# A change to a kernel

A Trainium2 kernel in raw Bass. Each change is traced through the code before it is run; then its result is given, and at the end why.

## The inputs

From the reference program:

~~~python
kernel_name = 'mk_gnn_preln_d4_gnn_r32_7fdc14'
~~~

The reference program's inputs, by name, type and shape:

~~~text
x: float32 [3125, 128]
src: int32 [53125]
dst: int32 [53125]
edge_type_8: int32 [53125]
edge_weight: float32 [53125]
L0_gnn_W1: float32 [128, 128]
L0_gnn_W2: float32 [128, 128]
L0_gnn_a_s: float32 [128]
L0_gnn_a_t: float32 [128]
L1_gnn_weight: float32 [4, 128, 128]
L1_gnn_w_comp: float32 [8, 4]
L1_gnn_root_weight: float32 [128, 128]
L1_gnn_bias: float32 [128]
L2_gnn_W1: float32 [128, 128]
L2_gnn_b1: float32 [128]
L2_gnn_g1: float32 [128]
L2_gnn_be1: float32 [128]
L2_gnn_W2: float32 [128, 128]
L2_gnn_b2: float32 [128]
L2_gnn_g2: float32 [128]
L2_gnn_be2: float32 [128]
L3_gnn_Wq1: float32 [128, 128]
L3_gnn_bq1: float32 [128]
L3_gnn_Wk1: float32 [128, 128]
L3_gnn_bk1: float32 [128]
L3_gnn_Wv1: float32 [128, 128]
L3_gnn_bv1: float32 [128]
L3_gnn_We1: float32 [1, 128]
L3_gnn_Ws1: float32 [128, 128]
L3_gnn_bs1: float32 [128]
L3_gnn_Wq2: float32 [128, 128]
L3_gnn_bq2: float32 [128]
L3_gnn_Wk2: float32 [128, 128]
L3_gnn_bk2: float32 [128]
L3_gnn_Wv2: float32 [128, 128]
L3_gnn_bv2: float32 [128]
L3_gnn_We2: float32 [1, 128]
L3_gnn_Ws2: float32 [128, 128]
L3_gnn_bs2: float32 [128]
~~~

## The kernel

This version passes the check below. Parts that the changes do not touch are left out, as marked.

~~~python
import concourse.bass as bass
from concourse import mybir
from contextlib import ExitStack
class Tally:
    def __init__(self, sem):
        self.sem, self.n, self.at = sem, 0, None
    def enter(self, i, per):
        self.at = (i, per, self.n)
    def leave(self, trips):
        _, per, start = self.at
        self.n, self.at = start + per * trips, None
    def leave_iteration(self):
        assert self.n - self.at[2] == self.at[1], (self.n - self.at[2], self.at[1])
    def step(self, instruction):
        instruction.then_inc(self.sem, 1)
        self.n += 1
        return self.value()
    def value(self):
        return self.n if self.at is None else self.at[0] * self.at[1] + self.n
def gnn_stack_kernel(nc, A, out):
    f32, bf16, i32, u32 = mybir.dt.float32, mybir.dt.bfloat16, mybir.dt.int32, mybir.dt.uint32
    ALU, ACT, AX = mybir.AluOpType, mybir.ActivationFunctionType, mybir.AxisListType
    ds = bass.ds
    N, D = A["x"].shape
    E = A["src"].shape[0]
    P = 128
    TPG, GPC = 4, 8
    TPC = TPG * GPC
    NCH = -(-E // (P * TPC))
    T = NCH * TPC
    EP = T * P
    NB = 2 * -(-(N + P) // (2 * P))
    NP = NB * P
    NPAIR = NB // 2
    NG = NCH * GPC
    FREE = GPC
    ONE = 2
    HEADS, HD = 4, D // 4
    NREL, NBASE = A["L1_gnn_w_comp"].shape
    BIG = 1e30
    EPS = 1e-5
    LASTROWS = N - (N // P) * P
    FULLB = N // P
    assert NCH * TPC * P - E < P and TPC * HEADS == P
    ctx = ExitStack()
    with ctx:
        ctx.enter_context(nc.allow_non_contiguous_dma(reason="columns of a few vectors, and one value for each window"))
        def sb(name, shape, dt=f32):
            return ctx.enter_context(nc.sbuf_tensor(name, shape, dt))
        def sem(name):
            return ctx.enter_context(nc.semaphore(name))
        def dram(name, shape, dt=f32):
            return nc.dram_tensor(name, shape, dt).ap()
        dpad = dram("dst_padded", (EP + 2,), i32)
# ... lines 55 to 64 left out
        numT = sb("sums_transposed", [P, NP])
        extT = sb("extra_sums_transposed", [8, NP])
# ... lines 67 to 79 left out
        bpen = sb("end_penalty_reversed", [P, NCH, P], bf16)
        prefF = sb("start_seen_penalty", [P, NCH, P], bf16)
        prefB = sb("end_ahead_penalty", [P, NCH, P], bf16)
        penF_row = sb("tile_penalty_forward", [1, NCH, HEADS, TPC + 1], bf16)
        penB_row = sb("tile_penalty_backward_reversed", [1, NCH, HEADS, TPC], bf16)
        cont_row = sb("chunk_continues", [1, NCH])
        baseI = sb("window_base", [1, NCH * GPC], i32)
        nbI = sb("shared_node", [1, NCH], i32)
        Sb = sb("edge_node_onehot", [P, GPC, TPG, P])
        prod = sb("query_key_products", [P, 2, TPG * D])
        msg = sb("messages", [P, 2, TPG, D])
        STa = sb("window_distance", [P, 2, TPG * P], bf16)
        ST = sb("node_edge_onehot", [P, 2, TPG * P])
        drow_sb = sb("dst_in_window_row", [P, 2, (GPC // 2) * TPG * P], bf16)
        qwin = sb("query_window", [P, GPC, 132])
        alpha = sb("scores", [P, HEADS, TPC])
        alphax = sb("scan_scores", [P, HEADS, TPC])
        qwe = sb("query_edge_term", [P, HEADS, TPC])
        am = sb("scores_below_max", [P, HEADS, TPC])
        pe8 = sb("edge_factors", [P, 8, TPC])
        Fs = sb("forward_max", [P, P])
        Bs = sb("backward_max", [P, P])
# ... lines 102 to 104 left out
        SF = sb("tile_forward_max", [1, HEADS, TPC + 1])
# ... lines 106 to 142 left out
        ones_f = sb("ones", [P, P])
        headmask = sb("head_mask", [P, HEADS])
        sel_deg = sb("degree_row_selector", [8, P])
        done_mark = sb("done_mark", [1, 1])
        sbrow = sb("tile_backward_row", [1, P])
        wcomp = sb("relation_coefficients", [P, NREL * NBASE])
        blk2 = sb("transposed_block_next", [P, 2, P])
        ring4 = ring[:].rearrange("p (t w) -> p t w", w=2 * D)
        stage = Sb[:].rearrange("p g t j -> p (g t j)")
        stage2 = [stage[:, 0:1024], stage[:, 1024:2048]]
        hdT = vbuf[:, 0:NP]
        dinvT = ring[:, TPC * D:TPC * D + NP]
        W1nat, W2nat, g1nat, g2nat = (prod[:, 0, m * D:(m + 1) * D] for m in range(4))
        basisW = prod[:, 1, :].rearrange("p (b d) -> p b d", d=D)
        wqT = ST[:, 0, 0:2 * P].rearrange("p (q d) -> p q d", d=P)
        iota_i = numblk[:, 0, :].bitcast(i32)
        dst3 = [ring[:, j * NCH * P:(j + 1) * NCH * P].rearrange("q (c p) -> q c p", p=P) for j in range(3)]
        base_col = ring[0:TPC, 3 * NCH * P:3 * NCH * P + NCH]
        penB_in = ring[0:1, 3 * NCH * P + P:3 * NCH * P + P + NCH * P // 2].bitcast(bf16).rearrange("q (c h t) -> q c h t", h=HEADS, t=TPC)
        src_in = vbuf[0:TPC, 0:NCH * P].rearrange("q (c p) -> q c p", p=P)
        type_in = vbuf[0:TPC, NCH * P:2 * NCH * P].rearrange("q (c p) -> q c p", p=P)
        ew_in = numT[0:TPC, 0:NCH * P].rearrange("q (c p) -> q c p", p=P)
        dst_rel = numT[0:TPC, NCH * P:2 * NCH * P].rearrange("q (c p) -> q c p", p=P)
        drow_out = msg[0:TPC].rearrange("p a t d -> p (a t d)").bitcast(bf16)[:, 0:NCH * P].rearrange("q (c p) -> q c p", p=P)
        wx = hT[:].rearrange("p (b d) -> p b d", d=D)
        QX = [ctx.enter_context(nc.psum_tensor(f"QX{i}", [P, TPG, 256], f32)) for i in range(2)]
        NU = [ctx.enter_context(nc.psum_tensor(f"NU{i}", [P, 512], f32)) for i in range(2)]
        MID = ctx.enter_context(nc.psum_tensor("MID", [P, 512], f32))
        MTB = ctx.enter_context(nc.psum_tensor("MTB", [P, 512], f32))
        QXf = [q[:].rearrange("p t w -> p (t w)") for q in QX]
        names = """consts_ready edges_zeroed edges_loaded dst_copied pads_stored dst_loaded x_zeroed x_loaded
            weights_in1 weights_in2 lanes_ready lanesT_ready lanesT_used drow_stored pen_stored pen_loaded idx_ready
            wT_ready wT_used wmul_ready prep_done src_ready
            dve act_own pool_own
            idx_copied slot_taken k_used v_kept rows_used
            drow_in0 drow_in1 st_ready expand_done prod_done qwe_kept
# ... lines 179 to 182 left out
            blk_copied fin_psum fin_used ext_psum ext_used deg_psum deg_sqrt deg_used fin_ready x_ready
            gsum_psum gsum_ready gsq_ready gcn_done h4_row h4_psum h4_block out_stored0 out_stored1 xo_ready
            numT_ready den_ready hT_all deg_ready""".split()
        S = {n: sem(n) for n in names}
        gathered = [sem(f"gathered{g}") for g in range(GPC)]
        qwin_in = [sem(f"qwin_in{g}") for g in range(GPC)]
        NDL = 16 * (3 * HEADS + TPG + 2)
        STORES = [2, 1, 1, 1, 2, 2]
        NWEIGHTS = 6 + 2 * 10 + 4 + 6
        PER = {False: 8, True: 14}
        SBASE = [0, 4 * NG, 5 * NG, NG, 2 * NG, 3 * NG]
        STB = [16 + 16 * NPAIR * sum(STORES[:n + 1]) for n in range(6)]
        block = ctx.enter_context(nc.Block())
        ATT = [dict(k=0, H=1, table=att0_d, width=132, win=q0_d, ww=4, v0=0),
               dict(k=1, H=HEADS, table=kv_d, width=2 * D, win=q_d, ww=132, v0=D),
               dict(k=2, H=HEADS, table=kv_d, width=2 * D, win=q_d, ww=132, v0=D)]
        LIN = [dict(k=0, table=rel_d, idx=relI), dict(k=1, table=gcn_d, idx=srcI), dict(k=2, table=gcn_d, idx=srcI)]
        ORDER = ["att0", "lin0", "lin1", "lin2", "att1", "att2"]
# ... lines 201 to 203 left out
        def _(sp):
# ... lines 205 to 213 left out
            for name, to in (("src", src_in.bitcast(i32)), ("edge_type_8", type_in.bitcast(i32)), ("edge_weight", ew_in)):
# ... lines 215 to 218 left out
                sp.dma_start(to[rows:rows + 1, NCH - 1, 0:E - full - rows * P],
                             A[name][full + rows * P:E].unsqueeze(0)).then_inc(S["edges_loaded"], 16)
            sp.wait_ge(S["dst_copied"], 16)
            sp.wait_ge(S["pads_stored"], 32)
            for j in range(3):
                v = dpad[j:j + EP].rearrange("(c t p) -> t c p", t=TPC, p=P)
                for h in range(HEADS):
                    sp.dma_start(dst3[j].bitcast(i32)[TPC * h:TPC * h + TPC], v).then_inc(S["dst_loaded"], 16)
            bv = dpad[1:EP + 1].rearrange("(c t p) -> t c p", t=TPC, p=P)
            for r in range(TPG):
                sp.dma_start(base_col.bitcast(i32)[r::TPG, :], bv[::TPG, :, 0]).then_inc(S["dst_loaded"], 16)
            sp.dma_start(baseI[:], dpad[1:EP + 1].rearrange("(g q) -> g q", q=TPG * P)[:, 0].unsqueeze(0)).then_inc(S["dst_loaded"], 16)
            sp.dma_start(nbI[:], dpad[0:EP].rearrange("(c q) -> c q", q=TPC * P)[:, 0].unsqueeze(0)).then_inc(S["dst_loaded"], 16)
            sp.wait_ge(S["lanes_ready"], 1)
            sp.dma_start(drow.rearrange("(c t p) -> t c p", t=TPC, p=P), drow_out).then_inc(S["stored0"], 16)
            sp.wait_ge(S["lanes_ready"], 2)
            sp.dma_start(penrow_d[0].rearrange("c t -> t c"), prefF[0:TPC, :, P - 1]).then_inc(S["stored1"], 16)
            sp.dma_start(penrow_d[1].rearrange("c t -> t c"), prefB[0:TPC, :, 0]).then_inc(S["pen_stored"], 16)
# ... lines 237 to 241 left out
            def store_tables(n, parts):
                with sp.Fori(0, NPAIR) as i:
                    for k in range(2):
                        sp.wait_ge(S["staged"], ONE + 2 * NPAIR * n + 2 * i + k + 1)
                        for m, (table, width, off) in enumerate(parts):
                            ins = sp.dma_start(table[ds((2 * i + k) * P, P), :], stage2[k][:, off:off + width])
                            ins.then_inc(S[f"stored{k}"], 16)
            def attention_inputs(a):
                b = att_base(a)
                with sp.Fori(0, NCH) as c:
                    for g in range(GPC):
                        if g % (GPC // 2) == 0:
                            half = g // (GPC // 2)
                            sp.wait_ge(S["st_ready"], ONE + b + GPC * c)
                            sp.dma_start(drow_sb[:, half, :], drow[ds(c * TPC * P + half * TPC * P // 2, TPC * P // 2)]
                                         .unsqueeze(0).broadcast_to([P, TPC * P // 2])).then_inc(S[f"drow_in{half}"], 16)
                        base = sp.value_load(baseI[0:1, ds(c * GPC + g, 1)], min_val=0, max_val=N)
                        sp.wait_ge(S["expand_done"], ONE + b + GPC * c)
                        sp.dma_start(qwin[:, g, 0:a["ww"]], a["win"][ds(base, P), :]).then_inc(qwin_in[g], 16)
            store_tables(0, [(att0_d, 132, 0), (q0_d, 4, 129)])
            sp.wait_ge(S["stored0"], STB[0])
            sp.wait_ge(S["stored1"], STB[0])
            attention_inputs(ATT[0])
            store_tables(1, [(rel_d.rearrange("(n r) d -> n (r d)", r=NREL), NREL * D, 0)])
            store_tables(2, [(gcn_d, D, 0)])
# ... lines 267 to 277 left out
        def _(pool):
# ... lines 279 to 284 left out
            last.then_inc(S["edges_zeroed"], 1)
            pool.iota(iota_i, [[1, P]], base=0, channel_multiplier=0).then_inc(S["consts_ready"], 1)
            pool.iota(iota_pi[:], [[1, 1]], base=0, channel_multiplier=1).then_inc(S["consts_ready"], 1)
            pool.memset(ones_row[:], 1.0)
            pool.memset(eps_t[:], EPS).then_inc(S["consts_ready"], 1)
# ... lines 290 to 299 left out
            pool.memset(delta_ext0[:], 0.0)
            pool.memset(extT[:], 0.0).then_inc(S["consts_ready"], 1)
            def gathers(n, table, width, idx, free, base):
                pool.wait_ge(S["stored0"], STB[n])
                pool.wait_ge(S["stored1"], STB[n])
                rows = ring[:, 0:TPC * width].rearrange("p (t w) -> p t w", w=width)
                HG = GPC // 2
                def copy_indices(c, half, done):
                    if half:
                        pool.wait_ge(S[free[-1]], base[-1] + FREE + GPC * c)
                        pool.sem_inc(S["slot_taken"], 1)
                    elif done is not None:
                        for g in range(HG):
                            pool.wait_ge(gathered[g], 16 * TPG * (n * NCH + done))
                            pool.sem_inc(S["slot_taken"], 1)
                    pool.tensor_copy(idx_slot[:, HG * TPG * half:HG * TPG * (half + 1)],
                                     idx[:, ds(c * TPC + HG * TPG * half, HG * TPG)]).then_inc(S["idx_copied"], 1)
# ... lines 317 to 345 left out
        def _(act):
# ... lines 347 to 349 left out
            act.wait_ge(S["consts_ready"], 1)
            act.dma_start(dpad[0:1].unsqueeze(0), pads_sb[0:1, 0:1]).then_inc(S["pads_stored"], 16)
            act.dma_start(dpad[E + 1:EP + 2].unsqueeze(0), pads_sb[0:1, 1:EP + 2 - E]).then_inc(S["pads_stored"], 16)
            def load(dst, src):
                act.dma_start(dst, src).then_inc(S["weights_in1"], 16)
# ... lines 355 to 374 left out
            SC = HD ** -0.5
# ... lines 376 to 389 left out
            def deviations(m):
                act.wait_ge(S["stats_ready"], m + 1)
                act.activation(rstd[:], mv[:, :, 1], ACT.Sqrt, bias=eps_t[:]).then_inc(S["sqrt_done"], 1)
            def normed_blocks(i, k, m):
                act.wait_ge(S["hT_psum"], ONE + NB * m + 2 * i)
                act.activation(hrow[:, k, :], xN[:, ds(2 * i + k, 1), :].rearrange("p a d -> p (a d)"), ACT.Relu,
                               bias=nbias[:, ds(2 * i + k, 1)], scale=rstd[:, ds(2 * i + k, 1)]).then_inc(S["h_row"], 1)
            def stage_table(i, k, n):
                act.wait_ge(S["tab_psum"], ONE + NB * n + 2 * i + k + 1)
                act.wait_ge(S[f"stored{k}"], (STB[n - 1] if n else 16) + i * (16 * STORES[n]))
                if n == 0:
                    act.copy(stage2[k][:, 0:132], QXf[k][:, 0:132]).then_inc(S["tab_kept"], 1)
                elif n == 1:
                    act.copy(stage2[k][:, 0:NREL * D], QXf[k][:, 0:NREL * D]).then_inc(S["staged"], 1)
                elif n in (2, 3):
                    act.activation(stage2[k][:, 0:D], QXf[k][:, 0:D], ACT.Copy,
                                   scale=dinvN[:, ds(2 * i + k, 1)]).then_inc(S["staged"], 1)
                else:
                    act.copy(stage2[k][:, 0:388], QXf[k][:, 0:388]).then_inc(S["staged"], 1)
            def norm_tables(m, n):
                deviations(m)
                act.wait_ge(S["norm_ready"], m + 1)
                with act.Fori(0, NPAIR) as i:
                    for k in range(2):
                        normed_blocks(i, k, m)
                    for k in range(2):
                        stage_table(i, k, n)
            def attention(a):
# ... lines 418 to 424 left out
                def targets_and_values(c, g):
                    if g % (GPC // 2) == 0:
                        act.wait_ge(S[f"drow_in{g // (GPC // 2)}"], 16 * cb + 16 * (c + 1))
                    q = g % (GPC // 2) * TPG * P
                    act.wait_ge(S["expand_done"], ONE + b + GPC * c + max(g - 1, 0))
                    own.step(act.activation(STa[:, g % 2, :], drow_sb[:, g // (GPC // 2), q:q + TPG * P], ACT.Abs,
                                            bias=neg_iota_p[:]))
# ... lines 432 to 439 left out
                def edge_terms(c, g):
                    act.wait_ge(S["k_used"], (a["k"] - 1) * (NG + FREE) + FREE + GPC * c + g + 1)
                    act.wait_ge(S["alpha_ready"], ONE + cb + c)
                    act.copy(qwe[:, :, TPG * g:TPG * (g + 1)].rearrange("p h t -> p t h"),
                             QX[g % 2][:, :, D:D + HEADS]).then_inc(S["qwe_kept"], 1)
                def front(c):
                    for g in range(GPC):
                        targets_and_values(c, g)
                        if L3 and g:
                            edge_terms(c, g - 1)
                    if L3:
                        edge_terms(c, GPC - 1)
                def exponentials(c):
                    act.wait_ge(S["am_ready"], ONE + cb + c + 1)
                    act.wait_ge(S["nu_ready"], ONE + b + GPC * c)
                    rws = H if L3 else 2
                    act.activation(pe8[:, 0:rws, :], am[:, 0:rws, :], ACT.Exp).then_inc(S["p_ready"], 1)
                    act.wait_ge(S["fac_psum"], cb + c + 1)
                    act.wait_ge(S["rescaled"], ONE + cb + c)
                    act.activation(facs[:, 0:1], MTB[:, P:P + 1], ACT.Exp)
                    ex = 8 if L3 else 3
                    act.activation(facs[0:ex, 1:2], MTB[0:ex, P + 1:P + 2], ACT.Exp).then_inc(S["fac_ready"], 1)
                front(0)
                with act.Fori(0, NCH - 1) as c:
# ... lines 464 to 469 left out
            def copy_blocks(i, k, f, src):
                b = ds((2 * i + k) * P, P)
                act.wait_ge(S["fin_psum"], ONE + NB * f + 2 * i)
                if f in (1, 3, 4):
                    act.copy(blkT[:, k, :], hT[:, b])
                if f in (3, 4):
                    act.copy(extblk[:, k, :], extT[:, b])
                act.copy(numblk[:, k, :], src[:, b]).then_inc(S["blk_copied"], 1)
# ... lines 478 to 495 left out
            def graph_norm(j):
                act.wait_ge(S["numT_ready"], 3 + j)
                act.activation(vbuf[:, 0:N], numT[:, 0:N], ACT.Identity, accum_out=small[:, 0:1]).then_inc(S["gsum_ready"], 1)
                act.wait_ge(S["gsq_ready"], 2 * j + 1)
                act.activation(vbuf[:, 0:N], numT[:, 0:N], ACT.Square, bias=small[:, 2:3], accum_out=small[:, 3:4]
                               ).then_inc(S["gsum_ready"], 1)
                act.wait_ge(S["gsum_psum"], 2 * j + 2)
                act.activation(small[:, 4:5], MTB[:, 1:2], ACT.Sqrt, bias=eps_t[:], scale=1.0 / (N * D)).then_inc(S["sqrt_done"], 1)
                act.wait_ge(S["gsq_ready"], 2 * j + 2)
                act.activation(hT[:], numT[:], ACT.Relu, bias=small[:, 7:8], scale=small[:, 6:7]).then_inc(S["hT_all"], 1)
            graph_norm(0)
            act.wait_ge(S["hT_all"], 1)
# ... lines 508 to 532 left out
        def _(dve):
# ... lines 534 to 536 left out
            def then(ins):
                dve.wait_ge(d.sem, d.step(ins))
            def tt(o, x, y, op):
                return dve.tensor_tensor(o, x, y, op)
# ... lines 541 to 551 left out
            dve.wait_ge(S["edges_loaded"], 16 * 9)
            dve.tensor_copy(src_in, src_in.bitcast(i32)).then_inc(S["src_ready"], 1)
            dve.tensor_copy(type_in, type_in.bitcast(i32)).then_inc(S["src_ready"], 1)
            dve.wait_ge(S["weights_in1"], 16 * NWEIGHTS)
            for q in range(2):
                dve.tensor_scalar(WeH8[q][:, 4:8], headmask[:], wecol[:, q:q + 1], None, ALU.mult).then_inc(S["we_ready"], 1)
            dve.wait_ge(S["dst_loaded"], NDL)
            i3 = [x.bitcast(i32) for x in dst3]
            then(tt(dst_rel, i3[1][0:TPC], base_col.bitcast(i32).unsqueeze(2).broadcast_to([TPC, NCH, P]), ALU.subtract))
# ... lines 561 to 575 left out
            dve.tensor_copy(dstP[:], NU[0][:, 0:T])
            dve.tensor_copy(startP[:], NU[1][:, 0:T]).then_inc(S["idx_ready"], 2)
            dve.memset(numT[:], 0.0).then_inc(S["zeroed"], 1)
            dve.wait_ge(S["pen_loaded"], 16 * 2 * HEADS)
            then(dve.tensor_copy(penB_row[:].rearrange("q c h t -> q (c h) t")[:, :, ::-1],
# ... lines 581 to 584 left out
            def norm_stats(m):
                for b in range(NB):
                    last = dve.bn_stats(stats[:, b, :], xN[:, b, :])
                then(last)
                for b in range(NB):
                    last = dve.bn_aggr(mv[:, b, :], stats[:, b, :])
                last.then_inc(S["stats_ready"], 1)
                dve.wait_ge(S["sqrt_done"], m + 1 + (2 if m == 3 else 0))
                then(dve.reciprocal(rstd[:], rstd[:]))
                dve.scalar_tensor_tensor(nbias[:], mv[:, :, 0], -1.0, rstd[:], ALU.mult, ALU.mult).then_inc(S["norm_ready"], 1)
            def transposed_block(i, k, m, n, to):
                dve.wait_ge(S["hT_psum"], ONE + NB * m + 2 * i + k + 1)
                if n:
                    dve.tensor_copy(hT[:, ds((2 * i + k) * P, P)], NU[k][:, 256:384])
                dve.wait_ge(S["tab_psum"], ONE + NB * n + 2 * i)
                dve.tensor_copy(to[:, k, :], NU[k][:, 256:384]).then_inc(S["hT_block"], 1)
            def norm_tables(m, n):
                norm_stats(m)
                with dve.Fori(0, NPAIR) as i:
                    for k in range(2):
                        transposed_block(i, k, m, n, blkT)
                    if n == 0:
                        for k in range(2):
                            dve.wait_ge(S["tab_kept"], 2 * i + k + 1)
                            dve.tensor_copy(wx[:, ds(2 * i + k, 1), :].rearrange("p a d -> p (a d)"), QXf[k][:, 0:D])
                            tt(stage2[k][:, 132:133], stage2[k][:, 130:131], stage2[k][:, 131:132], ALU.max
                               ).then_inc(S["staged"], 1)
            def attention(a):
                b, cb, H = att_base(a), a["k"] * NCH, a["H"]
                L3 = a["k"] > 0
                LN = P
# ... lines 616 to 627 left out
                def products(c, g):
                    dve.wait_ge(S["expand_done"], ONE + b + GPC * c + g + 1)
                    dve.wait_ge(gathered[g], gb + 16 * TPG * (c + 1))
                    if g >= 2:
                        dve.wait_ge(d.sem, d.value())
                    tt(prod[:, g % 2, :].rearrange("p (t w) -> p t w", w=D), QX[g % 2][:, :, 0:D],
                       rows[:, TPG * g:TPG * g + TPG, 0:D], ALU.mult).then_inc(S["k_used"], 1)
                def head_sums(c, g):
                    dve.wait_ge(S["k_used"], kb + GPC * c + g + 1)
                    d.step(dve.tensor_reduce(
                        alphax[:, :, TPG * g:TPG * g + TPG].rearrange("p h t -> p t h"),
                        prod[:, g % 2, :].rearrange("p (t h d) -> p t h d", t=TPG, h=HEADS), AX.X, ALU.add))
                def at(x, c):
                    return x[:, c, :] if isinstance(c, int) else x[:, ds(c, 1), :].rearrange("p a d -> p (a d)")
                def softmax_factors(c, shared):
                    def onehots(g0, g1):
                        for g in range(g0, g1):
                            tt(Sb[:, g], iota_j[:].unsqueeze(1).broadcast_to([P, TPG, P]),
                               dstP[:, ds(c * TPC + TPG * g, TPG)].unsqueeze(2).broadcast_to([P, TPG, P]),
                               ALU.is_equal).then_inc(S["s_ready"], 1)
                    if L3:
                        dve.wait_ge(S["qwe_kept"], ONE + (a["k"] - 1) * NG + GPC * c + GPC)
                        then(tt(am[:], qwe[:], ewP[:, ds(c * TPC, TPC)].unsqueeze(1).broadcast_to([P, HEADS, TPC]), ALU.mult))
                        tt(alpha[:], am[:], alphax[:], ALU.add).then_inc(S["alpha_ready"], 1)
                        dve.wait_ge(S["alpha_ready"], ONE + cb + c + 1)
                        scan_in = alpha
                    else:
                        dve.wait_ge(S["expand_done"], ONE + b + GPC * c + GPC)
                        dve.wait_ge(S["v_kept"], vb + GPC * c + GPC)
                        qx = QXf[0][:, 0:4 * TPC].rearrange("p (t w) -> p t w", w=4)
# ... lines 658 to 660 left out
                    onehots(0, 2)
                    dve.wait_ge(S["xT_ready"], cb + c + 1)
                    fp = at(fpen, c)
                    bp = at(bpen, c)
# ... lines 665 to 667 left out
                    onehots(2, 4)
                    dve.wait_ge(S["rows_ready"], cb + c + 1)
                    then(dve.tensor_copy(rin[:, :, 1:TPC + 1], MID[0:1, P:P + LN].rearrange("p (h t) -> p h t", h=HEADS)))
                    penF = penF_row[:, ds(c, 1), :, :].rearrange("p a h t -> p (a h t)")
# ... lines 672 to 680 left out
                    onehots(4, 6)
                    dve.wait_ge(S["cols_ready"], cb + c + 1)
                    pf = at(prefF, c)
                    pb = at(prefB, c)
# ... lines 685 to 687 left out
                    onehots(6, 8)
                    dve.wait_ge(S["MT_ready"], cb + c + 1)
                    mt = MTB[:, 0:LN].rearrange("p (h t) -> p h t", h=HEADS)
                    last = tt(am[:, 0:H, :], alpha[:, 0:H, :], mt[:, 0:H, :], ALU.subtract)
# ... lines 692 to 703 left out
                    dve.tensor_copy(rin[:, 0:HEADS, 0:1], SF[:, 0:HEADS, TPC:TPC + 1])
                    dve.wait_ge(S["fac_ready"], cb + c + 1)
                    dve.wait_ge(S["nu_used"], ONE + b + GPC * c)
                    dve.tensor_scalar(numT[:, ds(shared, 1)], numT[:, ds(shared, 1)], facs[:, 0:1], None, ALU.mult)
                    dve.tensor_scalar(extT[0:ex, ds(shared, 1)], extT[0:ex, ds(shared, 1)], facs[0:ex, 1:2], None, ALU.mult
                                      ).then_inc(S["rescaled"], 1)
                    dve.wait_ge(S["p_ready"], cb + c + 1)
                    if L3:
                        tt(pe8[:, HEADS:2 * HEADS, :], pe8[:, 0:HEADS, :],
                           ewP[:, ds(c * TPC, TPC)].unsqueeze(1).broadcast_to([P, HEADS, TPC]), ALU.mult).then_inc(S["factors_ready"], 1)
                    else:
                        tt(pe8[:, 1, :], pe8[:, 1, :], startP[:, ds(c * TPC, TPC)], ALU.mult).then_inc(S["factors_ready"], 1)
                    dve.wait_ge(S["rescaled"], ONE + cb + c + 1)
                def add_sums(c, g, base):
                    dve.wait_ge(S["nu_ready"], ONE + b + GPC * c + g + 1)
                    dve.wait_ge(S["nu_used"], ONE + b + GPC * c + g)
                    w = ds(base[g], P)
                    tt(numT[:, w], numT[:, w], NU[g % 2][:, 0:P], ALU.add)
                    tt(extT[0:ex, w], extT[0:ex, w], NU[g % 2][0:ex, P:2 * P], ALU.add).then_inc(S["nu_used"], 1)
                def messages(c, g):
                    dve.wait_ge(S["v_kept"], vb + GPC * c + g + 1)
                    dve.wait_ge(S["nu_ready"], ONE + b + GPC * c + max(g - 1, 0))
                    v = vals[:, TPG * g:TPG * g + TPG, 0:D].rearrange("p t (h d) -> p t h d", h=H)
                    f = pe8[:, 0:H, TPG * g:TPG * g + TPG].rearrange("p h t -> p t h").unsqueeze(3).broadcast_to([P, TPG, H, D // H])
                    tt(msg[:, g % 2].rearrange("p t (h d) -> p t h d", h=H), v, f, ALU.mult).then_inc(S["msg_ready"], 1)
                def chunk(c, ahead):
                    base = [dve.value_load(baseI[0:1, ds(c * GPC + g, 1)], min_val=0, max_val=N) for g in range(GPC)]
                    shared = dve.value_load(nbI[0:1, ds(c, 1)], min_val=0, max_val=N)
                    softmax_factors(c, shared)
                    for g in range(GPC):
                        messages(c, g)
                        if g:
                            add_sums(c, g - 1, base)
                        if ahead and L3:
                            products(c + 1, g)
                            if g:
                                head_sums(c + 1, g - 1)
                    if ahead and L3:
                        head_sums(c + 1, GPC - 1)
                    add_sums(c, GPC - 1, base)
                if L3:
                    for g in range(GPC):
                        products(0, g)
                        if g:
                            head_sums(0, g - 1)
                    head_sums(0, GPC - 1)
# ... lines 750 to 754 left out
                chunk(NCH - 1, False)
                dve.wait_ge(S["nu_used"], ONE + b + NG)
            def linear(p):
                b = p["k"] * NG
                for k in range(2):
                    dve.wait_ge(S[f"stored{k}"], STB[1 + p["k"]])
                with dve.Fori(0, NCH) as c:
                    base = [dve.value_load(baseI[0:1, ds(c * GPC + g, 1)], min_val=0, max_val=N) for g in range(GPC)]
                    for g in range(GPC):
                        if g == 0:
                            dve.wait_ge(S["rows_used"], p["k"] * (NG + FREE) + FREE + GPC * c)
                        tt(Sb[:, g], iota_j[:].unsqueeze(1).broadcast_to([P, TPG, P]),
                           dstP[:, ds(c * TPC + TPG * g, TPG)].unsqueeze(2).broadcast_to([P, TPG, P]),
                           ALU.is_equal).then_inc(S["s_ready"], 1)
                    for g in range(GPC):
                        dve.wait_ge(S["rows_used"], p["k"] * (NG + FREE) + FREE + GPC * c + g + 1)
                        dve.wait_ge(S["lin_used"], ONE + b + GPC * c + g)
                        w = ds(base[g], P)
                        tt(numT[:, w], numT[:, w], NU[g % 2][:, 0:P], ALU.add).then_inc(S["lin_used"], 1)
                dve.wait_ge(S["lin_used"], ONE + b + NG)
            def extras():
                dve.wait_ge(S["ext_psum"], EXT[0] + 1)
                EXT[0] += 1
                then(dve.tensor_copy(exN[:].rearrange("p b e -> p (b e)"), MID[:, 0:8 * NB]))
            EXT = [0]
            dve.wait_ge(S["x_loaded"], 32)
# ... lines 781 to 818 left out
            with dve.Fori(0, NPAIR) as i:
                for k in range(2):
                    xb = xN[:, ds(2 * i + k, 1), :].rearrange("p a d -> p (a d)")
                    dve.wait_ge(S["fin_psum"], ONE + NB + 2 * i + k + 1)
                    dve.scalar_tensor_tensor(xb, NU[k][:, 0:P], 0.0, xb, ALU.max, ALU.add).then_inc(S["fin_used"], 1)
            dve.wait_ge(S["fin_used"], ONE + 2 * NB)
            then(dve.memset(numT[:], 0.0))
            norm_tables(2, 2)
            def graph_layer(j):
# ... lines 828 to 832 left out
                then(tt(numT[:], numT[:], hdT, ALU.add))
                tt(numT[:], numT[:], dinvT, ALU.mult).then_inc(S["numT_ready"], 1)
                dve.wait_ge(S["gsum_ready"], 2 * j + 1)
                bc, gc, bec = (gcol[:, 3 * j + m:3 * j + m + 1] for m in range(3))
                dve.scalar_tensor_tensor(small[:, 1:2], bc, float(N), small[:, 0:1], ALU.mult, ALU.add
                                         ).then_inc(S["gsum_done"], 1)
                dve.wait_ge(S["gsum_psum"], 2 * j + 1)
                dve.scalar_tensor_tensor(small[:, 2:3], MTB[:, 0:1], -1.0 / (N * D), bc, ALU.mult, ALU.add).then_inc(S["gsq_ready"], 1)
                dve.wait_ge(S["sqrt_done"], 3 + j + 1)
                then(dve.reciprocal(small[:, 5:6], small[:, 4:5]))
# ... lines 843 to 849 left out
            with dve.Fori(0, NPAIR) as i:
                for k in range(2):
                    xb = xN[:, ds(2 * i + k, 1), :].rearrange("p a d -> p (a d)")
                    dve.wait_ge(S["fin_psum"], ONE + 2 * NB + 2 * i + k + 1)
                    tt(xb, NU[k][:, 0:P], xb, ALU.add).then_inc(S["fin_used"], 1)
            dve.wait_ge(S["fin_used"], ONE + 3 * NB)
            then(dve.memset(extT[:], 0.0))
            norm_tables(3, 4)
            for j in range(2):
# ... lines 859 to 863 left out
                with dve.Fori(0, NPAIR) as i:
                    d.enter(i, 2 + 2 * j)
                    for k in range(2):
# ... lines 867 to 871 left out
                        if j == 0:
                            dve.wait_ge(S["hT_psum"], ONE + 4 * NB + 2 * i)
                            tt(hrow[:, k, :], tmpA[:, k, :], NU[k][:, P:2 * P], ALU.add).then_inc(S["h_row"], 1)
                        else:
                            then(tt(tmpA[:, k, :], tmpA[:, k, :], NU[k][:, P:2 * P], ALU.add))
# ... lines 877 to 887 left out
        def _(pe):
            I = ident
            for name in ("expand_done", "nu_ready", "hT_psum", "tab_psum", "fin_psum"):
                pe.sem_inc(S[name], ONE)
            def mm(o, l, r, start=True, stop=True):
                return pe.matmul(o, l, r, start=start, stop=stop)
            pe.wait_ge(S["ident_ready"], 1)
# ... lines 895 to 923 left out
            def transpose_row(i, k, m, n):
                pe.wait_ge(S["h_row"], ONE + NB * m + 2 * i + k + 1)
                pe.wait_ge(S["hT_block"], ONE + NB * n + 2 * i)
                pe.transpose(NU[k][:, 256:384], hrow[:, k, :], I[:]).then_inc(S["hT_psum"], 1)
            def table_block(i, k, n, block):
                pe.wait_ge(S["hT_block"], ONE + NB * n + 2 * i + k + 1)
# ... lines 930 to 943 left out
            def norm_tables(m, n):
                with pe.Fori(0, NPAIR) as i:
                    for k in range(2):
                        transpose_row(i, k, m, n)
                    for k in range(2):
                        table_block(i, k, n, blkT)
            def attention(a):
                b, cb, H = att_base(a), a["k"] * NCH, a["H"]
                L3 = a["k"] > 0
                LN = P
                ex = 8 if L3 else 3
                kb = (a["k"] - 1) * (NG + FREE) + FREE
                sb0 = SBASE[a["k"]]
                def expand(c, g):
                    pe.wait_ge(S["st_ready"], ONE + b + GPC * c + g + 1)
                    pe.wait_ge(qwin_in[g], 16 * cb + 16 * (c + 1))
                    if L3:
                        pe.wait_ge(S["k_used"], kb + GPC * c + max(g - 1, 0))
                        pe.wait_ge(S["qwe_kept"], ONE + (a["k"] - 1) * NG + GPC * c + max(g - 1, 0))
                    elif g == 0:
                        pe.wait_ge(S["am_ready"], ONE + cb + c)
                    for t in range(TPG):
                        to = QX[g % 2][:, t, 0:132] if L3 else QXf[0][:, 4 * (TPG * g + t):4 * (TPG * g + t) + 4]
                        last = mm(to, ST[:, g % 2, t * P:(t + 1) * P], qwin[:, g, 0:a["ww"]])
                    last.then_inc(S["expand_done"], 1)
                def softmax_moves(c):
                    pe.wait_ge(S["alpha_ready"], ONE + cb + c + 1)
                    x = (alpha if L3 else alphax)[:].rearrange("p h t -> p (h t)")
                    pe.transpose(MID[:, 0:P], x, I[:]).then_inc(S["xT_ready"], 1)
                    pe.wait_ge(S["scans_ready"], cb + c + 1)
                    mm(MID[0:1, P:2 * P], Fs[:, P - 1:P], I[:])
                    mm(MID[0:1, 2 * P:3 * P], Bs[:, 0:1], I[:]).then_inc(S["rows_ready"], 1)
                    pe.wait_ge(S["rowscan_ready"], cb + c + 1)
                    mm(MID[:, 384:385], before_row[:], ones_row[:, 0:1])
                    mm(MID[:, 385:386], after_row[:], ones_row[:, 0:1]).then_inc(S["cols_ready"], 1)
                    pe.wait_ge(S["M_ready"], cb + c + 1)
                    pe.transpose(MTB[:, 0:P], Ms[:], I[:]).then_inc(S["MT_ready"], 1)
                    pe.wait_ge(S["delta_ready"], cb + c + 1)
                    mm(MTB[:, P:P + 1], delta_feat[:], ones_row[:, 0:1])
                    mm(MTB[0:ex, P + 1:P + 2], (delta_ext3 if L3 else delta_ext0)[:, 0:ex], ones_row[:, 0:1]
                       ).then_inc(S["fac_psum"], 1)
                    pe.wait_ge(S["factors_ready"], cb + c + 1)
                def window_sums(c, g):
                    pe.wait_ge(S["s_ready"], sb0 + GPC * c + g + 1)
                    pe.wait_ge(S["nu_used"], ONE + b + GPC * c + max(g - 1, 0))
                    for t in range(TPG):
                        mm(NU[g % 2][0:ex, P:2 * P], pe8[:, 0:ex, TPG * g + t], Sb[:, g, t, :], t == 0, t == TPG - 1)
                    pe.wait_ge(S["msg_ready"], ONE + b + GPC * c + g + 1)
                    for t in range(TPG):
                        last = mm(NU[g % 2][:, 0:P], msg[:, g % 2, t, :], Sb[:, g, t, :], t == 0, t == TPG - 1)
                    last.then_inc(S["nu_ready"], 1)
                for g in range(GPC):
                    expand(0, g)
                with pe.Fori(0, NCH - 1) as c:
                    softmax_moves(c)
                    for g in range(GPC):
# ... lines 1000 to 1004 left out
            def linear(p, n):
                b, sb0 = p["k"] * NG, SBASE[3 + p["k"]]
                rows = ring[:, 0:TPC * D].rearrange("p (t w) -> p t w", w=D)
                pe.sem_inc(S["rows_used"], FREE)
                with pe.Fori(0, NCH) as c:
                    for g in range(GPC):
                        pe.wait_ge(gathered[g], n * 16 * TPG * NCH + 16 * TPG * (c + 1))
                        pe.wait_ge(S["s_ready"], sb0 + GPC * c + g + 1)
                        pe.wait_ge(S["lin_used"], ONE + b + GPC * c + max(g - 1, 0))
                        for t in range(TPG):
                            last = mm(NU[g % 2][:, 0:P], rows[:, TPG * g + t, :], Sb[:, g, t, :], t == 0, t == TPG - 1)
                        last.then_inc(S["rows_used"], 1)
            def transposes_of_extras(j):
                pe.wait_ge(S["numT_ready"], (1, 5, 6)[j])
                for b in range(NB):
                    last = pe.transpose(MID[:, 8 * b:8 * b + 8], extT[:, b * P:(b + 1) * P], I[0:8, 0:8])
                last.then_inc(S["ext_psum"], 1)
            def finish_block(i, k, f):
# ... lines 1023 to 1041 left out
            def self_loops(j):
                for q in range(13):
                    if q > 1:
                        pe.wait_ge(S["gcn_pre_used"], 13 * j + q - 1)
                    if q == 0:
                        pe.wait_ge(S["staged"], ONE + NB * (3 + j))
                    mm(QXf[q % 2][:, 0:256], (G1T, G2T)[j][:], hT[:, 256 * q:256 * q + 256]).then_inc(S["gcn_pre_psum"], 1)
            def graph_sums(j):
                pe.wait_ge(S["gsum_done"], j + 1)
                mm(MTB[:, 0:1], ones_f[:], small[:, 1:2]).then_inc(S["gsum_psum"], 1)
                pe.wait_ge(S["gsum_ready"], 2 * j + 2)
                mm(MTB[:, 1:2], ones_f[:], small[:, 3:4]).then_inc(S["gsum_psum"], 1)
            norm_tables(0, 0)
            attention(ATT[0])
# ... lines 1056 to 1059 left out
            for q in range(13):
                pe.wait_ge(S["deg_sqrt"], max(q, 1))
                mm(QXf[q % 2][:, 0:256], sel_deg[:], extT[:, 256 * q:256 * q + 256]).then_inc(S["deg_psum"], 1)
            norm_tables(1, 1)
            linear(LIN[0], 1)
# ... lines 1065 to 1095 left out
def kernel(**inputs):
# ... lines 1097 to 1102 left out
    for name, value in inputs.items():
        a = _np.ascontiguousarray(value)
        arrays[f"in_{name}_dram"] = a
        args[name] = nc.dram_tensor(f"in_{name}_dram", a.shape, _mybir.dt.from_np(a.dtype), kind="ExternalInput").ap()
    out = nc.dram_tensor("out_0_dram", inputs["x"].shape, _mybir.dt.float32, kind="ExternalOutput").ap()
# ... lines 1108 to 1111 left out
~~~

## The check

Each version is built for the chip and then run in the instruction-level simulator with its race detector on. The run must end, and the outputs must be finite and agree with the reference within bounds. A version can fail by a data race, a semaphore race, a deadlock, NaN or inf, wrong values, a read of memory that it has not written, or a refusal by the build. The simulator fills memory that was never written with NaN and refuses most reads of bytes that still belong to an earlier tile.

## Change 1, to the kernel above

~~~diff
--- before.py
+++ after.py
@@ -33,8 +33,9 @@
     NP = NB * P
     NPAIR = NB // 2
     NG = NCH * GPC
+    QS = 2
     FREE = GPC
-    ONE = 2
+    ONE = 8
     HEADS, HD = 4, D // 4
     NREL, NBASE = A["L1_gnn_w_comp"].shape
     BIG = 1e30
@@ -83,7 +84,7 @@
         penF_row = sb("tile_penalty_forward", [1, NCH, HEADS, TPC + 1], bf16)
         penB_row = sb("tile_penalty_backward_reversed", [1, NCH, HEADS, TPC], bf16)
         cont_row = sb("chunk_continues", [1, NCH])
-        baseI = sb("window_base", [1, NCH * GPC], i32)
+        baseI = sb("window_base", [1, NCH * TPC], i32)
         nbI = sb("shared_node", [1, NCH], i32)
         Sb = sb("edge_node_onehot", [P, GPC, TPG, P])
         prod = sb("query_key_products", [P, 2, TPG * D])
@@ -91,7 +92,7 @@
         STa = sb("window_distance", [P, 2, TPG * P], bf16)
         ST = sb("node_edge_onehot", [P, 2, TPG * P])
         drow_sb = sb("dst_in_window_row", [P, 2, (GPC // 2) * TPG * P], bf16)
-        qwin = sb("query_window", [P, GPC, 132])
+        qwin = sb("query_window", [P, QS, TPG, 132])
         alpha = sb("scores", [P, HEADS, TPC])
         alphax = sb("scan_scores", [P, HEADS, TPC])
         qwe = sb("query_edge_term", [P, HEADS, TPC])
@@ -146,13 +147,13 @@
         done_mark = sb("done_mark", [1, 1])
         sbrow = sb("tile_backward_row", [1, P])
         wcomp = sb("relation_coefficients", [P, NREL * NBASE])
-        blk2 = sb("transposed_block_next", [P, 2, P])
         ring4 = ring[:].rearrange("p (t w) -> p t w", w=2 * D)
         stage = Sb[:].rearrange("p g t j -> p (g t j)")
         stage2 = [stage[:, 0:1024], stage[:, 1024:2048]]
         hdT = vbuf[:, 0:NP]
         dinvT = ring[:, TPC * D:TPC * D + NP]
         W1nat, W2nat, g1nat, g2nat = (prod[:, 0, m * D:(m + 1) * D] for m in range(4))
+        blk2 = prod[:, 0, 0:2 * P].rearrange("p (k n) -> p k n", n=P)
         basisW = prod[:, 1, :].rearrange("p (b d) -> p b d", d=D)
         wqT = ST[:, 0, 0:2 * P].rearrange("p (q d) -> p q d", d=P)
         iota_i = numblk[:, 0, :].bitcast(i32)
@@ -169,6 +170,7 @@
         NU = [ctx.enter_context(nc.psum_tensor(f"NU{i}", [P, 512], f32)) for i in range(2)]
         MID = ctx.enter_context(nc.psum_tensor("MID", [P, 512], f32))
         MTB = ctx.enter_context(nc.psum_tensor("MTB", [P, 512], f32))
+        EX = [MID, MTB]
         QXf = [q[:].rearrange("p t w -> p (t w)") for q in QX]
         names = """consts_ready edges_zeroed edges_loaded dst_copied pads_stored dst_loaded x_zeroed x_loaded
             weights_in1 weights_in2 lanes_ready lanesT_ready lanesT_used drow_stored pen_stored pen_loaded idx_ready
@@ -186,10 +188,10 @@
         S = {n: sem(n) for n in names}
         gathered = [sem(f"gathered{g}") for g in range(GPC)]
         qwin_in = [sem(f"qwin_in{g}") for g in range(GPC)]
-        NDL = 16 * (3 * HEADS + TPG + 2)
+        NDL = 16 * (3 * HEADS + 3)
         STORES = [2, 1, 1, 1, 2, 2]
         NWEIGHTS = 6 + 2 * 10 + 4 + 6
-        PER = {False: 8, True: 14}
+        PER = {False: 8 + (TPG - 1) * GPC, True: 14 + (TPG - 1) * GPC}
         SBASE = [0, 4 * NG, 5 * NG, NG, 2 * NG, 3 * NG]
         STB = [16 + 16 * NPAIR * sum(STORES[:n + 1]) for n in range(6)]
         block = ctx.enter_context(nc.Block())
@@ -225,9 +227,8 @@
                 for h in range(HEADS):
                     sp.dma_start(dst3[j].bitcast(i32)[TPC * h:TPC * h + TPC], v).then_inc(S["dst_loaded"], 16)
             bv = dpad[1:EP + 1].rearrange("(c t p) -> t c p", t=TPC, p=P)
-            for r in range(TPG):
-                sp.dma_start(base_col.bitcast(i32)[r::TPG, :], bv[::TPG, :, 0]).then_inc(S["dst_loaded"], 16)
-            sp.dma_start(baseI[:], dpad[1:EP + 1].rearrange("(g q) -> g q", q=TPG * P)[:, 0].unsqueeze(0)).then_inc(S["dst_loaded"], 16)
+            sp.dma_start(base_col.bitcast(i32), bv[:, :, 0]).then_inc(S["dst_loaded"], 16)
+            sp.dma_start(baseI[:], dpad[1:EP + 1].rearrange("(g q) -> g q", q=P)[:, 0].unsqueeze(0)).then_inc(S["dst_loaded"], 16)
             sp.dma_start(nbI[:], dpad[0:EP].rearrange("(c q) -> c q", q=TPC * P)[:, 0].unsqueeze(0)).then_inc(S["dst_loaded"], 16)
             sp.wait_ge(S["lanes_ready"], 1)
             sp.dma_start(drow.rearrange("(c t p) -> t c p", t=TPC, p=P), drow_out).then_inc(S["stored0"], 16)
@@ -255,9 +256,10 @@
                             sp.wait_ge(S["st_ready"], ONE + b + GPC * c)
                             sp.dma_start(drow_sb[:, half, :], drow[ds(c * TPC * P + half * TPC * P // 2, TPC * P // 2)]
                                          .unsqueeze(0).broadcast_to([P, TPC * P // 2])).then_inc(S[f"drow_in{half}"], 16)
-                        base = sp.value_load(baseI[0:1, ds(c * GPC + g, 1)], min_val=0, max_val=N)
-                        sp.wait_ge(S["expand_done"], ONE + b + GPC * c)
-                        sp.dma_start(qwin[:, g, 0:a["ww"]], a["win"][ds(base, P), :]).then_inc(qwin_in[g], 16)
+                        sp.wait_ge(S["expand_done"], ONE + b + GPC * c + g - QS + 1)
+                        for t in range(TPG):
+                            base = sp.value_load(baseI[0:1, ds(c * TPC + TPG * g + t, 1)], min_val=0, max_val=N)
+                            sp.dma_start(qwin[:, g % QS, t, 0:a["ww"]], a["win"][ds(base, P), :]).then_inc(qwin_in[g], 16)
             store_tables(0, [(att0_d, 132, 0), (q0_d, 4, 129)])
             sp.wait_ge(S["stored0"], STB[0])
             sp.wait_ge(S["stored1"], STB[0])
@@ -714,12 +716,17 @@
                     else:
                         tt(pe8[:, 1, :], pe8[:, 1, :], startP[:, ds(c * TPC, TPC)], ALU.mult).then_inc(S["factors_ready"], 1)
                     dve.wait_ge(S["rescaled"], ONE + cb + c + 1)
-                def add_sums(c, g, base):
+                def add_sums(c, g):
                     dve.wait_ge(S["nu_ready"], ONE + b + GPC * c + g + 1)
                     dve.wait_ge(S["nu_used"], ONE + b + GPC * c + g)
-                    w = ds(base[g], P)
-                    tt(numT[:, w], numT[:, w], NU[g % 2][:, 0:P], ALU.add)
-                    tt(extT[0:ex, w], extT[0:ex, w], NU[g % 2][0:ex, P:2 * P], ALU.add).then_inc(S["nu_used"], 1)
+                    for t in range(TPG):
+                        w = ds(dve.value_load(baseI[0:1, ds(c * TPC + TPG * g + t, 1)], min_val=0, max_val=N), P)
+                        u = slice(t * P, (t + 1) * P)
+                        tt(numT[:, w], numT[:, w], NU[g % 2][:, u], ALU.add)
+                        last = tt(extT[0:ex, w], extT[0:ex, w], EX[g % 2][0:ex, u], ALU.add)
+                        if t < TPG - 1:
+                            then(last)
+                    last.then_inc(S["nu_used"], 1)
                 def messages(c, g):
                     dve.wait_ge(S["v_kept"], vb + GPC * c + g + 1)
                     dve.wait_ge(S["nu_ready"], ONE + b + GPC * c + max(g - 1, 0))
@@ -727,20 +734,19 @@
                     f = pe8[:, 0:H, TPG * g:TPG * g + TPG].rearrange("p h t -> p t h").unsqueeze(3).broadcast_to([P, TPG, H, D // H])
                     tt(msg[:, g % 2].rearrange("p t (h d) -> p t h d", h=H), v, f, ALU.mult).then_inc(S["msg_ready"], 1)
                 def chunk(c, ahead):
-                    base = [dve.value_load(baseI[0:1, ds(c * GPC + g, 1)], min_val=0, max_val=N) for g in range(GPC)]
                     shared = dve.value_load(nbI[0:1, ds(c, 1)], min_val=0, max_val=N)
                     softmax_factors(c, shared)
                     for g in range(GPC):
                         messages(c, g)
                         if g:
-                            add_sums(c, g - 1, base)
+                            add_sums(c, g - 1)
                         if ahead and L3:
                             products(c + 1, g)
                             if g:
                                 head_sums(c + 1, g - 1)
                     if ahead and L3:
                         head_sums(c + 1, GPC - 1)
-                    add_sums(c, GPC - 1, base)
+                    add_sums(c, GPC - 1)
                 if L3:
                     for g in range(GPC):
                         products(0, g)
@@ -759,7 +765,7 @@
                 for k in range(2):
                     dve.wait_ge(S[f"stored{k}"], STB[1 + p["k"]])
                 with dve.Fori(0, NCH) as c:
-                    base = [dve.value_load(baseI[0:1, ds(c * GPC + g, 1)], min_val=0, max_val=N) for g in range(GPC)]
+                    d.enter(c, (TPG - 1) * GPC)
                     for g in range(GPC):
                         if g == 0:
                             dve.wait_ge(S["rows_used"], p["k"] * (NG + FREE) + FREE + GPC * c)
@@ -769,8 +775,14 @@
                     for g in range(GPC):
                         dve.wait_ge(S["rows_used"], p["k"] * (NG + FREE) + FREE + GPC * c + g + 1)
                         dve.wait_ge(S["lin_used"], ONE + b + GPC * c + g)
-                        w = ds(base[g], P)
-                        tt(numT[:, w], numT[:, w], NU[g % 2][:, 0:P], ALU.add).then_inc(S["lin_used"], 1)
+                        for t in range(TPG):
+                            w = ds(dve.value_load(baseI[0:1, ds(c * TPC + TPG * g + t, 1)], min_val=0, max_val=N), P)
+                            last = tt(numT[:, w], numT[:, w], NU[g % 2][:, t * P:(t + 1) * P], ALU.add)
+                            if t < TPG - 1:
+                                then(last)
+                        last.then_inc(S["lin_used"], 1)
+                    d.leave_iteration()
+                d.leave(NCH)
                 dve.wait_ge(S["lin_used"], ONE + b + NG)
             def extras():
                 dve.wait_ge(S["ext_psum"], EXT[0] + 1)
@@ -956,7 +968,7 @@
                 sb0 = SBASE[a["k"]]
                 def expand(c, g):
                     pe.wait_ge(S["st_ready"], ONE + b + GPC * c + g + 1)
-                    pe.wait_ge(qwin_in[g], 16 * cb + 16 * (c + 1))
+                    pe.wait_ge(qwin_in[g], 16 * TPG * cb + 16 * TPG * (c + 1))
                     if L3:
                         pe.wait_ge(S["k_used"], kb + GPC * c + max(g - 1, 0))
                         pe.wait_ge(S["qwe_kept"], ONE + (a["k"] - 1) * NG + GPC * c + max(g - 1, 0))
@@ -964,7 +976,7 @@
                         pe.wait_ge(S["am_ready"], ONE + cb + c)
                     for t in range(TPG):
                         to = QX[g % 2][:, t, 0:132] if L3 else QXf[0][:, 4 * (TPG * g + t):4 * (TPG * g + t) + 4]
-                        last = mm(to, ST[:, g % 2, t * P:(t + 1) * P], qwin[:, g, 0:a["ww"]])
+                        last = mm(to, ST[:, g % 2, t * P:(t + 1) * P], qwin[:, g % QS, t, 0:a["ww"]])
                     last.then_inc(S["expand_done"], 1)
                 def softmax_moves(c):
                     pe.wait_ge(S["alpha_ready"], ONE + cb + c + 1)
@@ -987,10 +999,10 @@
                     pe.wait_ge(S["s_ready"], sb0 + GPC * c + g + 1)
                     pe.wait_ge(S["nu_used"], ONE + b + GPC * c + max(g - 1, 0))
                     for t in range(TPG):
-                        mm(NU[g % 2][0:ex, P:2 * P], pe8[:, 0:ex, TPG * g + t], Sb[:, g, t, :], t == 0, t == TPG - 1)
+                        mm(EX[g % 2][0:ex, t * P:(t + 1) * P], pe8[:, 0:ex, TPG * g + t], Sb[:, g, t, :])
                     pe.wait_ge(S["msg_ready"], ONE + b + GPC * c + g + 1)
                     for t in range(TPG):
-                        last = mm(NU[g % 2][:, 0:P], msg[:, g % 2, t, :], Sb[:, g, t, :], t == 0, t == TPG - 1)
+                        last = mm(NU[g % 2][:, t * P:(t + 1) * P], msg[:, g % 2, t, :], Sb[:, g, t, :])
                     last.then_inc(S["nu_ready"], 1)
                 for g in range(GPC):
                     expand(0, g)
@@ -1012,7 +1024,7 @@
                         pe.wait_ge(S["s_ready"], sb0 + GPC * c + g + 1)
                         pe.wait_ge(S["lin_used"], ONE + b + GPC * c + max(g - 1, 0))
                         for t in range(TPG):
-                            last = mm(NU[g % 2][:, 0:P], rows[:, TPG * g + t, :], Sb[:, g, t, :], t == 0, t == TPG - 1)
+                            last = mm(NU[g % 2][:, t * P:(t + 1) * P], rows[:, TPG * g + t, :], Sb[:, g, t, :])
                         last.then_inc(S["rows_used"], 1)
             def transposes_of_extras(j):
                 pe.wait_ge(S["numT_ready"], (1, 5, 6)[j])
~~~

### Trace

1. Hunks in order.
 - `ONE` goes from 2 to 8, and `QS = 2` is new.
 - `baseI` grows to `[1, NCH * TPC]`.
 - `qwin` becomes `[P, QS, TPG, 132]`.
 - `blk2` loses its own buffer and becomes `prod[:, 0, 0:2 * P]`.
 - `EX = [MID, MTB]` is new.
 - `NDL` and `PER` change.
 - `base_col` and `baseI` are loaded once per tile.
 - SP loads four windows per group, with a new `expand_done` wait.
 - `add_sums` and `linear` on the Vector engine add four windows per group.
 - `window_sums` on PE uses per-tile columns of `NU` and `EX`, `linear` uses those of `NU`, `expand` reads per-tile windows of `qwin`, and the `qwin_in` wait is multiplied by TPG.

2. Does `ONE` stay consistent? PE runs `pe.sem_inc(S[name], ONE)` for `expand_done`, `nu_ready`, `hT_psum`, `tab_psum` and `fin_psum`, and the printed waits all spell `ONE`. An increment of 8 already occurs as `pe.sem_inc(S["rows_used"], FREE)`. The seeding of `nu_used`, `lin_used`, `msg_ready` and `st_ready` is left out, so only the symbolic name can be followed there.

3. Load counts. `dst3` gives 3 × 4 = 12 DMAs, then `base_col`, `baseI` and `nbI` make 15. `NDL = 16 * (12 + 3)` agrees. `base_col` is [32, NCH] and `bv[:, :, 0]` is [32, NCH]. `baseI` takes `(g q)` with q=128, so T = NCH·32 entries, as allocated.

4. Do the relative indices match the windows? `dst_rel` subtracts `base_col` row t, now the first destination of tile t itself. Both `drow` and `dstP` carry tile-relative numbers, and SP and the Vector engine read `baseI` at `c * TPC + TPG * g + t`, the same tile. Padding is under 128 edges, so the last tile starts on a real edge, and base + 128 ≤ N + P ≤ NP. The four destinations are also narrower than the earlier group range.

5. The `qwin` ring. Group g writes slot g % 2 after `expand_done >= ONE + b + 8c + g - 1`.
 - c=0, g=0 waits 7 + b; g=1 waits 8 + b; g=2 waits 9 + b, which is group 0 expanded.
 - c=1, g=0 waits 15 + b, so group 6 of chunk 0 (slot 0) is done. g=7 waits 14 + b + 8c, so group 5 (slot 1) is done.
 - At the next attention, g=0 needs all but the last group, and that last group sits in slot 1.

 So every overwrite follows the read of its slot.

6. Could that wait deadlock with `drow_in1`, which SP issues only at g=4? Before it SP has waited for at most group 1 of this chunk (g=3 waits ONE + 2). Expanding groups 0 and 1 needs `st_ready` for 0 and 1, which come from half 0, and their `qwin` loads are already issued. For c+1 the `k_used` waits come from `products(c + 1, g)`, which need only `expand` of the same group. No cycle appears in the printed waits.

7. `qwin_in[g]`: four DMAs of 16 per chunk is 64, and PE waits `16 * TPG * cb + 16 * TPG * (c + 1)`. The first chunk waits 64, the second 128, and attention 1 starts from 64·NCH. Chunk c+1's loads on that semaphore start only after PE has consumed chunk c's group g, so no early count from the next load can fill it. The Trainium skill's warning about two in-flight DMAs sharing a semaphore is met because each wait asks for the full sum.

8. PSUM space: two `QX` at 4 KiB make 4 banks, two `NU`, `MID` and `MTB` make 8. `NU[g % 2]` columns 0 to 511 fill one bank, and `EX` rows 0:ex do likewise. Each matmul defaults to start and stop, so later ones clear bits of the bank but not data, as the Trainium skill states. Four single-matmul groups in disjoint columns keep their values.

9. Does `EX` collide with the softmax's use of `MID` and `MTB`? Into a chunk: PE ends `softmax_moves` with `pe.wait_ge(S["factors_ready"], cb + c + 1)`. The Vector engine issues that after `fac_ready`, which follows ACT's reads of `MTB[:, P:P + 1]` and column P+1, and after its own reads of `MID` and `mt`. So `window_sums` g=0 on `MID` and g=1 on `MTB` start with both free.

10. Out of a chunk: `softmax_moves(c+1)` writes `MID` after `alpha_ready`. The last `MID` reader is `add_sums(c, 6)`, and `add_sums(c, 7)` begins with `dve.wait_ge(S["nu_used"], ONE + b + GPC * c + g)` for g=7, so that read is complete. `MTB` is read last by `add_sums(c, 7)`; PE writes it only after `M_ready`, in the Vector engine's next chunk. That engine is a strict FIFO, and waits on its own completions lie between.

11. Inside a chunk, `window_sums(c, g)` waits `nu_used >= ONE + b + 8c + max(g-1, 0)`. For g=2 that is one finished `add_sums`, group 0, whose final instruction is the t=3 read of `EX[0]`. PE then writes `NU[0]`/`EX[0]` while the Vector engine reads `NU[1]`/`EX[1]`. For g=0 all of the previous chunk is demanded. Banks never meet.

12. Overlapping windows: tiles t and t+1 may touch the same `numT` columns. `then(last)` waits for the `extT` add, which follows the `numT` add on the same FIFO. The t=3 pair is covered by the next group's `nu_used` wait. In `linear`, three `then` and the last `lin_used` do the same.

13. Tally. `add_sums` runs 8 times with 3 steps, so 24 more: 8 + 24 = 32 and 14 + 24 = 38, as `PER` says. `linear` enters with 24, takes 24, and leaves with NCH trips. `products` waits `d.value()`, which still includes `head_sums(g - 2)`.

14. `NU` columns 256 to 511 are newly used. Earlier contents at 256:384 are read by `transposed_block` before `hT_block`; tables, stores and gathers follow from it, and PE waits `gathered` in `linear`, while attention waits `s_ready`, issued later by the Vector engine. Those reads are finished.

15. `blk2` in `prod[:, 0]`. Its uses are in left-out lines. The early aliases `W1nat` and others belong to preparation by name. If used between attentions, the last `head_sums` of attention 1 is counted in `d` and waited for by later `then` calls; attention 2's first `products` waits `gathered`, which needs the tables built from the block. No overlap is visible.

16. Space: `qwin` keeps 8·132·4 bytes. `baseI` gains 96·NCH bytes and `blk2` frees 1024. `dst_rel` inside `numT` bounds NCH by 13 (2·NCH·128 ≤ 3328), so growth is at most 224 bytes before padding. The total cannot be formed. Registers: 32 `value_load` per SP trip and 33 per Vector trip, against 8 and 9; each is used at once, and the builder's limit is not shown.

17. Weighing: no printed line gives a fault. The riskiest new access is the sums in `MID`/`MTB`, closed by the `factors_ready` wait going in and `alpha_ready`/`M_ready` coming out. The remaining doubt is registers, a tight SBUF and the unseen uses of `blk2`. The forecast is a pass.

Verdict before the run: it passes the check (chance of passing: 77 in 100).

### Result

The version passed the check.

## Why change 1 passed

A near version failed with a data race:

~~~text
RaceCondition: Single-core race (core 0)
WRITE(query_window) without proper synchronization with prior op READ(query_window) which is PE instruction #131, but this WRITE is only synchronized with PE instructions through #130. The current op is SDMA packets on HWDGE queue of SP (qSPDynamicHW) engines 0,1,2,3,4,5,6,7,8,9,10,11,12,13,14,15 (#99 on engine 0).
Prior Instruction I-13566 :  PE Matmult wait:S[am_ready]>=8 out=[dt.float32@QX0_set:[[1024, 128], [1, 4]]] in=[dt.float32@query_window_set:[[1056, 128], [1, 4]], dt.float32@node_edge_onehot_set:[[1024, 128], [1, 128]]] start_tensor_calc=True stop_tensor_calc=True tile_size=(128, 128) tile_position=(0, 0) 
[cut]
~~~

From that version to this one:

~~~diff
--- before.py
+++ after.py
@@ -257,5 +257,5 @@
                             sp.dma_start(drow_sb[:, half, :], drow[ds(c * TPC * P + half * TPC * P // 2, TPC * P // 2)]
                                          .unsqueeze(0).broadcast_to([P, TPC * P // 2])).then_inc(S[f"drow_in{half}"], 16)
-                        sp.wait_ge(S["expand_done"], ONE + b + GPC * c + g - QS)
+                        sp.wait_ge(S["expand_done"], ONE + b + GPC * c + g - QS + 1)
                         for t in range(TPG):
                             base = sp.value_load(baseI[0:1, ds(c * TPC + TPG * g + t, 1)], min_val=0, max_val=N)
~~~

The easiest place to break is the re-cut query buffer, which keeps its size but goes from eight slots of one window to two slots of four. `qwin` now has `QS = 2` slots of four windows, and SP refills slot `g % QS` while PE still expands earlier groups. The line that keeps it right is `sp.wait_ge(S["expand_done"], ONE + b + GPC * c + g - QS + 1)`. At c=0, group 2 waits for 9 + b. PE seeds 8 and adds one per expanded group, so this proves group 0, the last reader of slot 0, has finished. At c=1, group 0 waits for 15 + b, so groups 0 to 6 of the previous chunk are finished, and group 6 held slot 0.

The near version dropped the `+ 1`. Group 2 then waited for 8 + b, which the seed alone meets, so group 0 could still be reading slot 0. The message names that kind of pair: an SP queue DMA writing `query_window`, ordered only through PE #130, against the PE read #131. That read carries `wait:S[am_ready]>=8` and writes `QX0`, which fits the first matmul of `expand(0, 0)`. The writer is likely group 2's first window. The rule, from the message and the code: where a semaphore count is what orders a refill, as here, that count must include the slot's last reader. The chip is not run.

The trace in hindsight. Step 5 decided it: its values 7 + b, 8 + b, 9 + b, 15 + b and 14 + b + 8c recount correctly, and its claim that each overwrite follows the read of its slot is the very line the near version broke. Step 17 ranked the `MID`/`MTB` sums as the riskiest access; the near run shows only the query ring failing. No step that carries the verdict is false, but two statements go too far. Step 16's "each is used at once" does not hold for `shared`, which is loaded before `softmax_factors` and used at its `numT` rescale after several waits. Step 6's "need only `expand` of the same group" leaves out the `gathered[g]` wait in `products`. Steps 2, 10, 14 and 15 rest partly on left-out lines: the seeding, parts of the softmax, table building and the uses of `blk2`. The pass settles the doubts over registers and SBUF space, and in the simulator that over `blk2`.

To carry over. When a buffer is cut to a ring of QS slots, compute the refill's wait for the first reused slot and check that the count includes completion of the group that last read that slot, not merely the semaphore's seed.
